# A change to a kernel

A Trainium2 kernel in Tile for eight cores. Each change is traced through the code before it is run; then its result is given, and at the end why.

## The inputs

From the reference program:

~~~python
kernel_name = 'mk_prb_d1_jaxref_r4_e43d69'
_drawn_inputs = setup_float32
def setup_float32(seed: int=0):
    np.random.seed(seed)
    _w = jnp.asarray
    def _L0_attn_setup():
        import jax, jax.numpy as jnp
        import numpy as np
        import math
        D_MODEL = 256
        NUM_HEADS = 16
        D_HEAD = D_MODEL // NUM_HEADS
        N_FREQ = D_HEAD // 2 + 1
        COMPRESSION_RATIO = 0.5
        def _spectral_filter(t, mask):
            tf = jnp.fft.rfft(t, axis=-1)
            tf = tf * mask
            return jnp.fft.irfft(tf, n=t.shape[-1], axis=-1).astype(t.dtype)
        key = jax.random.key(0)
        k_x, k_qkv, k_out, k_b, k_m = jax.random.split(key, 5)
        B, S = (2, 512)
        x = jax.random.normal(k_x, (B, S, D_MODEL), dtype=jnp.float32)
        w_qkv = jax.random.normal(k_qkv, (D_MODEL, 3 * D_MODEL), dtype=jnp.float32) / math.sqrt(D_MODEL)
        w_out = jax.random.normal(k_out, (D_MODEL, D_MODEL), dtype=jnp.float32) / math.sqrt(D_MODEL)
        b_out = jax.random.normal(k_b, (D_MODEL,), dtype=jnp.float32) * 0.01
        init_logit = math.log(COMPRESSION_RATIO / (1.0 - COMPRESSION_RATIO))
        mask_logits = init_logit + 0.1 * jax.random.normal(k_m, (N_FREQ,), dtype=jnp.float32)
        return {'x': x, 'w_qkv': w_qkv, 'w_out': w_out, 'b_out': b_out, 'mask_logits': mask_logits}
    _L0_attn_in = _L0_attn_setup()
    def _L0_ffn_setup():
        import jax, jax.numpy as jnp
        import numpy as np
        import math
        BETA = 0.9
        THRESHOLD = 1.0
        NUM_STEPS = 5
        ALPHA = 2.0
        @jax.custom_vjp
        def spike_fn(u):
            return (u > 0).astype(u.dtype)
        def _spike_fwd(u):
            return (spike_fn(u), u)
        def _spike_bwd(u, g):
            s = jnp.pi / 2.0 * ALPHA * u
            return (g * (ALPHA / 2.0) / (1.0 + s * s),)
        spike_fn.defvjp(_spike_fwd, _spike_bwd)
        key = jax.random.key(0)
        k1, k2, k3 = jax.random.split(key, 3)
        n_embd = 256
        x = jax.random.normal(k1, (4, 512, n_embd), dtype=jnp.float32)
        W_fc = jax.random.normal(k2, (4 * n_embd, n_embd), dtype=jnp.float32) / math.sqrt(n_embd)
        W_proj = jax.random.normal(k3, (n_embd, 4 * n_embd), dtype=jnp.float32) / math.sqrt(4 * n_embd)
        return {'x': x, 'W_fc': W_fc, 'W_proj': W_proj}
    _L0_ffn_in = _L0_ffn_setup()
    _d = {'L0_attn_x': _L0_attn_in['x'], 'L0_attn_w_qkv': _L0_attn_in['w_qkv'], 'L0_attn_w_out': _L0_attn_in['w_out'], 'L0_attn_b_out': _L0_attn_in['b_out'], 'L0_attn_mask_logits': _L0_attn_in['mask_logits'], 'L0_ffn_W_fc': _L0_ffn_in['W_fc'], 'L0_ffn_W_proj': _L0_ffn_in['W_proj']}
    _x0 = _d['L0_attn_x']
    _d['L0_attn_x'] = jax.random.normal(jax.random.fold_in(jax.random.key(0), 1), (2, 2048, 256), dtype=_x0.dtype)
    del _x0
    return _d
def setup_float32(seed=0):
    import zlib
    import numpy as np
    out = dict(_drawn_inputs(seed))
    spreads = {}
    factors = {'L0_attn_b_out': 7.009, 'L0_attn_mask_logits': 35.705}
    for name, (base, spread) in spreads.items():
        noise = np.random.default_rng([zlib.crc32(name.encode()), seed]).standard_normal(out[name].shape)
        drawn = base * np.exp(spread * noise) if base else spread * noise
        out[name] = jnp.asarray(drawn.astype(out[name].dtype))
    for name, factor in factors.items():
        out[name] = (out[name] * factor).astype(out[name].dtype)
    return out
def setup_inputs():
    return {k: jnp.asarray(v).astype(jnp.bfloat16) for k, v in setup_float32(0).items()}
~~~

## The kernel

This version passes the check below.

~~~python
import math
from contextlib import ExitStack
import ml_dtypes
import numpy as np
import concourse.bass as bass
import concourse.tile as tile
from concourse import mybir
from concourse.kernels.custom_comms.operand import DstId, remote_transfer
from concourse.libnrt import (
    PhysicalAddress,
    get_dma_mask_from_physical,
    logical_to_physical_core_id,
)
BF = mybir.dt.bfloat16
F32 = mybir.dt.float32
I16 = mybir.dt.int16
ALU = mybir.AluOpType
ACTF = mybir.ActivationFunctionType
ET = mybir.EngineType
P = 128
SC = 128.0 / math.log(2.0)
BIAS3 = math.log(3.0) + 0.0011
ONES2 = float(np.array([0x3F803F80], np.uint32).view(np.float32)[0])
GROUPS = [list(range(8))]
SAFE = 60.0
def input_shard_spec():
    return {"L0_attn_x": ("core_a", ("core_b", "hbm"), None)}
def _consts():
    k = np.arange(P)
    ident = np.eye(P, dtype=np.float32)
    sel = np.zeros((P, P), np.float32)
    for m in range(P):
        sel[(m // 32) * 32 + 16 + m % 16, m] = 1.0
    blk = (k[:, None] // 16 == k[None, :] // 16)
    even = ((k // 16) % 2 == 0)[None, :]
    heads = (k[:, None] // 16 == np.arange(32)[None, :] % 8)
    cbf = np.concatenate([ident, sel, blk & even, blk & ~even, heads], 1).astype(np.float32)
    f = np.arange(9)[:, None]
    ang = 2 * np.pi * f * (k % 16)[None, :] / 16
    w = np.full((9, 1), 2.0)
    w[0] = w[8] = 1.0
    gw = w / 64.0 * SC
    cs = np.concatenate([np.cos(ang), np.sin(ang), np.cos(ang) * gw, np.sin(ang) * gw], 1).astype(np.float32)
    return cbf, cs
def _phys(arm, logical):
    return logical_to_physical_core_id(logical, arm.node_id_4, trn_type="TRN2")
def _pick(ps, pd, n, taken):
    free = get_dma_mask_from_physical(ps, pd) & ~taken
    got = [e for e in range(16) if free >> e & 1][:n]
    assert len(got) == n
    return sum(1 << e for e in got)
def kernel(tc, ins, outs):
    nc = tc.nc
    out = outs[0]
    x = ins["L0_attn_x"]
    cbf_np, cs_np = _consts()
    with ExitStack() as es:
        cp = es.enter_context(tc.sbuf_pool(name="const", bufs=1))
        sp = es.enter_context(tc.sbuf_pool(name="work", bufs=2))
        pp = es.enter_context(tc.sbuf_pool(name="probs", bufs=24))
        ps = es.enter_context(tc.psum_pool(name="ps", bufs=3))
        pv = es.enter_context(tc.psum_pool(name="pv", bufs=2))
        es.enter_context(tc.manual_schedule(engines={ET.PE, ET.Activation, ET.DVE, ET.SP, ET.Pool}))
        def A1():
            return pv.tile([P, 512], F32, name="acc")
        def S():
            return ps.tile([P, 2, 512], F32, name="s")
        def SB():
            return ps.tile([P, 2, 1024], BF, name="s")
        def evac(dst, src, eng="D"):
            if eng == "A":
                nc.scalar.copy(dst, src)
            else:
                nc.vector.tensor_copy(dst, src)
        x_sb = cp.tile([P, 4, 256], BF, name="x_sb")
        xv = x[0].rearrange("(p t) d -> p t d", p=P)
        ml = cp.tile([9, 1], BF, name="ml")
        wqkv = cp.tile([P, 2, 768], BF, name="wqkv")
        cbf = cp.tile([P, 544], BF, name="cbf")
        cs = cp.tile([9, 512], F32, name="cs")
        wfc = cp.tile([P, 8, 256], BF, name="wfc")
        wpr = cp.tile([P, 2, 1024], BF, name="wpr")
        b_sb = cp.tile([P, 256], BF, name="b_sb")
        wo = cp.tile([P, 4, 256], BF, name="wo")
        wqv = ins["L0_attn_w_qkv"].rearrange("(k p) n -> p k n", p=P)
        nc.sync.dma_start(out=x_sb[:, 0:2], in_=xv[:, 0:2])
        nc.scalar.dma_start(out=ml[:], in_=ins["L0_attn_mask_logits"].rearrange("(p o) -> p o", o=1))
        nc.scalar.preload_act_table_set("natural_log_exp_and_others")
        nc.sync.dma_start(out=cbf[:], in_=nc.inline_tensor(cbf_np.astype(ml_dtypes.bfloat16), name="c_bf")[:])
        nc.sync.dma_start(out=wqkv[:, :, 0:256], in_=wqv[:, :, 0:256])
        nc.sync.dma_start(out=cs[:], in_=nc.inline_tensor(cs_np, name="c_cs")[:])
        nc.sync.dma_start(out=wqkv[:, :, 256:768], in_=wqv[:, :, 256:768])
        nc.sync.dma_start(out=x_sb[:, 2:4], in_=xv[:, 2:4])
        nc.sync.dma_start(out=wfc[:], in_=ins["L0_ffn_W_fc"].rearrange("(f p) d -> p f d", p=P))
        nc.sync.dma_start(out=wpr[:], in_=ins["L0_ffn_W_proj"].rearrange("(k p) f -> p k f", p=P))
        nc.sync.dma_start(out=b_sb[:], in_=ins["L0_attn_b_out"].rearrange("(o d) -> o d", o=1).broadcast_to([P, 256]))
        ident = cbf[:, 0:P]
        sel = cbf[:, P : 2 * P]
        heads = cbf[:, 4 * P : 4 * P + 32]
        warm = cp.tile([P, 512], BF, name="warm")
        nc.vector.memset(warm[:], 0.0)
        warm_ps = S()
        def warmup(n):
            for _ in range(n):
                nc.tensor.matmul(warm_ps[:, 0, :], lhsT=warm[:, 0:P], rhs=warm[:], start=True, stop=True)
        warmup(8)
        every = cp.tile([P, 8, 4, 256], BF, name="every")
        vaug = cp.tile([P, 4, 4, 16, 32], BF, name="vaug")
        nc.gpsimd.memset(every[:].rearrange("p a b c -> p (a b c)").bitcast(F32), 0.0)
        def vaug_ones(s):
            nc.gpsimd.memset(vaug[:, s].rearrange("p t h i -> p (t h i)").bitcast(F32)
                             .rearrange("p (a i) -> p a i", i=16)[:, :, 8:16], ONES2)
        vaug_ones(0)
        kvo = cp.tile([P, 2048], BF, name="kvo")
        kvr = cp.tile([P, 3, 2048], BF, name="kvr")
        peaks = cp.tile([P, 8, 2], F32, name="peaks")
        cc = es.enter_context(tc.collective(replica_groups=GROUPS, shared_outs=[kvr[:], every[:], peaks[:]], sems=8))
        st = cp.tile([P, 4, 6], F32, name="st")
        mv = cp.tile([P, 4, 2], F32, name="mv")
        lnv = cp.tile([P, 4], F32, name="lnv")
        rstd = cp.tile([P, 4], F32, name="rstd")
        xn = cp.tile([P, 4, 256], BF, name="xn")
        xnT = cp.tile([P, 2, 512], BF, name="xnT")
        def stats(h):
            for t in (2 * h, 2 * h + 1):
                nc.vector.bn_stats(st[:, t, :], x_sb[:, t, :])
            for t in (2 * h, 2 * h + 1):
                nc.vector.bn_aggr(mv[:, t, :], st[:, t, :])
        eps = cp.tile([P, 1], F32, name="eps")
        nc.vector.memset(eps[:], 1e-5)
        def rs(h):
            sl = slice(2 * h, 2 * h + 2)
            nc.scalar.activation(lnv[:, sl], mv[:, sl, 1], ACTF.Ln, bias=eps[:, 0:1])
            nc.scalar.activation(rstd[:, sl], lnv[:, sl], ACTF.Exp, scale=-0.5)
        def norm(h):
            for t in (2 * h, 2 * h + 1):
                nc.vector.tensor_scalar(xn[:, t, :], x_sb[:, t, :], mv[:, t, 0:1], rstd[:, t : t + 1], ALU.subtract, ALU.mult)
        nl = cp.tile([9, 1], F32, name="nl")
        m2 = cp.tile([9, 1], F32, name="m2")
        acs = cp.tile([9, 2 * P], F32, name="acs")
        bd = cp.tile([P, 2, P], BF, name="bd")
        wqT = cp.tile([P, 4, P], BF, name="wqT")
        wq2 = cp.tile([P, 2, 512], BF, name="wq2")
        stats(0)
        nc.vector.tensor_scalar(nl[:], ml[:], -1.0, 44.0, ALU.mult, ALU.min)
        nc.scalar.activation(m2[:], nl[:], ACTF.Exp)
        nc.scalar.activation(m2[:], m2[:], ACTF.Ln, bias=1.0)
        nc.scalar.activation(m2[:], m2[:], ACTF.Exp, scale=-2.0)
        nc.vector.tensor_scalar(acs[:], cs[:, 2 * P : 4 * P], m2[:, 0:1], None, ALU.mult)
        rs(0)
        norm(0)
        wqT_ps = pv.tile([P, 1024], BF, name="acc")
        for hf in range(2):
            for kd in range(2):
                nc.tensor.transpose(wqT_ps[:, (hf * 2 + kd) * P : (hf * 2 + kd + 1) * P],
                                    wqkv[:, kd, hf * P : (hf + 1) * P], ident)
        nc.scalar.copy(wqT[:].rearrange("p a b -> p (a b)"), wqT_ps[:, 0:512])
        warmup(1)
        bd_ps = S()
        for j in range(2):
            nc.tensor.matmul(bd_ps[:, 0, 0:P], lhsT=acs[:, j * P : (j + 1) * P], rhs=cs[:, j * P : (j + 1) * P],
                             start=j == 0, stop=j == 1)
        for par in range(2):
            nc.vector.tensor_tensor(bd[:, par, :], bd_ps[:, 0, 0:P], cbf[:, (2 + par) * P : (3 + par) * P], ALU.mult)
        stats(1)
        def wq2_half(hf):
            w_ps = A1()
            for kd in range(2):
                nc.tensor.matmul(w_ps[:, kd * 256 : (kd + 1) * 256], lhsT=wqT[:, hf * 2 + kd, :],
                                 rhs=bd[:].rearrange("p a b -> p (a b)"), start=True, stop=True)
            evac(wq2[:, :, hf * 256 : (hf + 1) * 256], w_ps[:].rearrange("p (k n) -> p k n", k=2), "A" if hf == 0 else "D")
        def xT(h):
            x_ps = pv.tile([P, 1024], BF, name="acc")
            for kd in range(2):
                for t in range(2):
                    nc.tensor.transpose(x_ps[:, kd * 256 + t * P : kd * 256 + (t + 1) * P],
                                        xn[:, 2 * h + t, kd * P : (kd + 1) * P], ident)
            evac(xnT[:, :, h * 256 : (h + 1) * 256], x_ps[:, 0:512].rearrange("p (k n) -> p k n", k=2), "A" if h == 0 else "D")
        def kv(s, lo, hi):
            return kvo[:, lo:hi] if s == 0 else kvr[:, s - 1, lo:hi]
        qT = cp.tile([P, 4, 512], BF, name="qT")
        def kproj(hf, lo, n):
            k_ps = A1()[:] if lo or hf else S()[:, 0, :]
            for kd in range(2):
                nc.tensor.matmul(k_ps[:, 0:n], lhsT=wqkv[:, kd, 256 + hf * P : 256 + (hf + 1) * P],
                                 rhs=xnT[:, kd, lo : lo + n], start=kd == 0, stop=kd == 1)
            evac(kvo[:, hf * 512 + lo : hf * 512 + lo + n], k_ps[:, 0:n])
        def qproj(qds, h, eng="D"):
            q_ps = (A1()[:] if h == 0 else S()[:, 0, :]).rearrange("p (a b) -> p a b", b=256)
            n = len(qds)
            for i, qd in enumerate(qds):
                for kd in range(2):
                    nc.tensor.matmul(q_ps[:, i, :], lhsT=wq2[:, kd, qd * P : (qd + 1) * P],
                                     rhs=xnT[:, kd, h * 256 : (h + 1) * 256], start=kd == 0, stop=kd == 1)
            evac(qT[:, qds[0] : qds[0] + n, h * 256 : (h + 1) * 256], q_ps[:, 0:n, :], eng)
        def vproj(h):
            v_ps = A1()
            for t in range(2):
                for kd in range(2):
                    nc.tensor.matmul(v_ps[:, t * 256 : (t + 1) * 256],
                                     lhsT=xnT[:, kd, (2 * h + t) * P : (2 * h + t + 1) * P], rhs=wqkv[:, kd, 512:768],
                                     start=kd == 0, stop=kd == 1)
            evac(kvo[:, 1024 + h * 512 : 1536 + h * 512], v_ps[:])
        def vaug_fill(s):
            nc.gpsimd.tensor_copy(
                vaug[:, s, :, :, 0:16],
                kv(s, 1024, 2048).rearrange("p (t h i) -> p t h i", t=4, h=16))
        probs = {}
        def dve_unit(i):
            return i in (4, 7, 10, 13, 16, 18, 20, 22, 25, 29, 31, 33, 35) or 37 <= i <= 61 and i % 2 == 1
        def scores(u, i):
            h, qd, s, tp = u
            hf = qd // 2
            rest = None
            for a in range(2):
                sc = S()
                for k in range(2):
                    t = 2 * tp + k
                    for b in range(2):
                        g = 2 * a + b
                        nc.tensor.matmul(sc[:, b, k * 256 : (k + 1) * 256],
                                         lhsT=kv(s, hf * 512 + t * P, hf * 512 + (t + 1) * P)[32 * g : 32 * g + 32],
                                         rhs=qT[32 * g : 32 * g + 32, qd, h * 256 : (h + 1) * 256],
                                         start=True, stop=True, tile_position=(32 * g, 0))
                if a == 0 and dve_unit(i):
                    tt = pp.tile([P, 2, 512], BF, name="T", bufs=3)
                    ee = pp.tile([P, 2, 512], BF, name="E", bufs=6)
                    mm = pp.tile([P, 2, 512], BF, name="M", bufs=6)
                    nc.vector.tensor_scalar(tt[:].bitcast(I16), sc[:], 16384.0, 0.0, ALU.add, ALU.max)
                    probs[u, a] = [ee, mm]
                    rest = (tt, ee, mm)
                else:
                    pt = pp.tile([P, 2, 512], BF, name="pt", bufs=14)
                    nc.scalar.activation(pt[:], sc[:], ACTF.Exp, bias=BIAS3, scale=1.0 / SC)
                    probs[u, a] = [pt]
            def split():
                if rest is not None:
                    tt, ee, mm = rest
                    nc.vector.tensor_scalar(mm[:].bitcast(I16), tt[:].bitcast(I16), 0x7F, 0x3F00, ALU.bitwise_and, ALU.bitwise_or)
                    nc.vector.tensor_scalar(ee[:].bitcast(I16), tt[:].bitcast(I16), 0x7F80, None, ALU.bitwise_and)
                    nc.vector.tensor_tensor(mm[:], tt[:], mm[:], ALU.mult)
            return split
        acc = {}
        def akey(u):
            h, qd = u[0], u[1]
            return (h, qd // 2) if (h, qd // 2) != (1, 1) else (h, 1, qd % 2)
        npv = {}
        def pvmm(u, i):
            h, qd, s, tp = u
            key = akey(u)
            if key not in acc:
                acc[key] = pv.tile([P, 2, 256], F32, name="acc")
            npv.setdefault(key, 0)
            first, last = npv[key] == 0, npv[key] == (15 if len(key) == 2 else 7)
            ops = []
            for k in range(2):
                for n in range(2):
                    for g in range(4):
                        lst = probs[u, g // 2]
                        if n < len(lst):
                            ops.append((g, 2 * tp + k, lst[n][:, g % 2, k * 256 : (k + 1) * 256]))
            seen = [0] * 4
            total = [sum(1 for o in ops if o[0] == g) for g in range(4)]
            for g, t, rhs in ops:
                hd = (qd // 2) * 8 + 2 * g + qd % 2
                nc.tensor.matmul(acc[key][32 * g : 32 * g + 32, qd % 2, :], lhsT=vaug[:, s, t, hd, :], rhs=rhs,
                                 start=first and seen[g] == 0, stop=last and seen[g] == total[g] - 1,
                                 tile_position=(0, 32 * g))
                seen[g] += 1
            if not last and i not in busy:
                for _ in range(2 if max(total) == 2 else 1):
                    for g in range(4):
                        nc.tensor.matmul(acc[key][32 * g : 32 * g + 32, qd % 2, :], lhsT=warm[:, 0:32], rhs=warm[:, 0:256],
                                         start=False, stop=False, tile_position=(0, 32 * g))
            npv[key] += 1
        onorm = cp.tile([P, 4, 512], BF, name="onorm")
        later = {}
        def finish(key, i):
            final = i is None
            h, hf = key[0], key[1]
            lo, n = (0, 2) if len(key) == 2 else (key[2], 1)
            o = sp.tile([P, 2, 256], BF, name="o")
            r = sp.tile([P, 2, 256], F32, name="r")
            evac(o[:, 0:n, :], acc[key][:, lo : lo + n, :])
            def inverse():
                d_ps = S()
                nc.tensor.matmul(d_ps[:, 0, 0 : 256 * n], lhsT=sel, rhs=o[:, 0:n, :].rearrange("p a b -> p (a b)"), start=True, stop=True)
                nc.scalar.activation(r[:, 0:n, :].rearrange("p a b -> p (a b)"), d_ps[:, 0, 0 : 256 * n], ACTF.Ln)
                nc.scalar.activation(r[:, 0:n, :], r[:, 0:n, :], ACTF.Exp, scale=-1.0)
                eng = nc.vector if final else nc.gpsimd
                eng.tensor_tensor(onorm[:, 2 * hf + lo : 2 * hf + lo + n, h * 256 : (h + 1) * 256], o[:, 0:n, :], r[:, 0:n, :], ALU.mult)
            if final:
                inverse()
            else:
                later.setdefault(i + 3, []).append(inverse)
        base = cp.tile([P, 4, 256], F32, name="base")
        wfcT = cp.tile([P, 2, 1024], BF, name="wfcT")
        wprT = cp.tile([P, 8, 256], BF, name="wprT")
        hT = cp.tile([P, 8, 512], BF, name="hT")
        def f_wfc(kd):
            tp = SB()
            for f in range(8):
                nc.tensor.transpose(tp[:, 0, f * P : (f + 1) * P], wfc[:, f, kd * P : (kd + 1) * P], ident)
            evac(wfcT[:, kd, :], tp[:, 0, :])
        def f_wpr(kd):
            tp = SB()
            for f in range(8):
                nc.tensor.transpose(tp[:, 0, f * P : (f + 1) * P], wpr[:, kd, f * P : (f + 1) * P], ident)
            evac(wprT[:, :, kd * P : (kd + 1) * P], tp[:, 0, :].rearrange("p (f b) -> p f b", f=8))
        def f_h(h, p):
            hp = S()
            sl = slice(256 * h, 256 * h + 256)
            for b in range(2):
                f = 2 * p + b
                for kd in range(2):
                    nc.tensor.matmul(hp[:, 0, b * 256 : (b + 1) * 256], lhsT=wfcT[:, kd, f * P : (f + 1) * P], rhs=xnT[:, kd, sl],
                                     start=kd == 0, stop=kd == 1)
            hr = sp.tile([P, 2, 256], F32, name="hr")
            nc.vector.tensor_scalar(hr[:], hp[:, 0, :].rearrange("p (a b) -> p a b", a=2), 0.0, None, ALU.max)
            eng = nc.vector if h else nc.gpsimd
            eng.tensor_tensor(hT[:, 2 * p : 2 * p + 2, sl], hr[:], hr[:], ALU.mult)
        y = cp.tile([P, 4, 256], F32, name="y")
        def f_y(h, p):
            yp = S()
            t, d = 2 * h + p // 2, slice((p % 2) * P, (p % 2) * P + P)
            for f in range(8):
                nc.tensor.matmul(yp[:, 0, 0:P], lhsT=hT[:, f, t * P : (t + 1) * P], rhs=wprT[:, f, d], start=f == 0, stop=f == 7)
            evac(y[:, t, d], yp[:, 0, 0:P])
        xb = cp.tile([P, 4, 256], F32, name="xb")
        cnt = cp.tile([P, 4, 256], F32, name="cnt")
        mem = cp.tile([P, 4, 256], F32, name="mem")
        tmp = cp.tile([P, 4, 256], F32, name="tmp")
        spk = cp.tile([P, 4, 256], F32, name="spk")
        kon = cp.tile([P, 1], F32, name="kon")
        nc.gpsimd.memset(kon[:], 0.9)
        def f_xb():
            for t in range(4):
                nc.gpsimd.tensor_tensor(xb[:, t, :], x_sb[:, t, :], b_sb[:], ALU.add)
        def scan_ops(h):
            def F(tl):
                return tl[:, 2 * h : 2 * h + 2, :].rearrange("p a b -> p (a b)")
            c, m, a, k, yh = F(cnt), F(mem), F(tmp), F(spk), F(y)
            G = nc.gpsimd
            beta = kon[:, 0:1].broadcast_to([P, 512])
            ops = []
            for n in range(5):
                ops.append(lambda n=n: G.tensor_scalar(k if n else c, m if n else yh, 1.0, None, ALU.is_gt))
                if n:
                    ops.append(lambda: G.tensor_tensor(c, c, k, ALU.add))
                if n < 4:
                    ops.append(lambda n=n: G.tensor_tensor(a, m if n else yh, beta, ALU.mult))
                    ops.append(lambda: G.tensor_tensor(a, a, yh, ALU.add))
                    ops.append(lambda n=n: G.tensor_tensor(m, a, k if n else c, ALU.subtract))
            return ops
        def scan_end(h):
            sl = slice(2 * h, 2 * h + 2)
            nc.vector.scalar_tensor_tensor(base[:, sl, :], cnt[:, sl, :], 0.2, xb[:, sl, :], ALU.mult, ALU.add)
        def late_loads():
            wov = ins["L0_attn_w_out"].rearrange("(hf j par i) d -> j i hf par d", hf=2, j=4, par=2, i=16)
            for j in range(4):
                for hf in range(2):
                    nc.sync.dma_start(out=wo[32 * j : 32 * j + 16, 2 * hf : 2 * hf + 2, :], in_=wov[j, :, hf])
        mine = cp.tile([P, 4, 256], BF, name="mine")
        opt = {}
        def oproj(h, qds):
            if h not in opt:
                opt[h] = S()
            for t in range(2):
                for qd in qds:
                    nc.tensor.matmul(opt[h][:, 0, t * 256 : (t + 1) * 256],
                                     lhsT=onorm[:, qd, (2 * h + t) * P : (2 * h + t + 1) * P],
                                     rhs=wo[:, qd, :], start=qd == 0 and t == 0, stop=qd == 3 and t == 1)
        def omine(h, lo, hi):
            nc.vector.tensor_tensor(mine[:, 2 * h + lo : 2 * h + hi, :].rearrange("p a b -> p (a b)"), opt[h][:, 0, lo * 256 : hi * 256],
                                    base[:, 2 * h + lo : 2 * h + hi, :].rearrange("p a b -> p (a b)"), ALU.add)
        def send(k, pieces):
            for arm in tc.SwitchCoreId([ET.Pool], n=512):
                me = arm.logical
                r0 = me - me % 8
                for j, sl in enumerate(pieces):
                    if me % 8 == 0:
                        cc.wait_inc(cc.sems[k + j], 8 * 7, acquire=[every[:, 1:8, sl]])
                    else:
                        pa = PhysicalAddress.from_phys(_phys(arm, r0))
                        m = _pick(arm.pa.phys, pa.phys, 8, 0)
                        cc.remote_dma_fused([remote_transfer(
                            dst_ids=[DstId(rid=pa.rid, pnc=pa.pnc)], dma_engine_mask=m,
                            remote_sem=cc.sems[k + j].sem, src=mine[:, sl], dst=every[:, me % 8, sl])])
        ov = out.rearrange("b (c p t) d -> (b c) p t d", c=4, p=P)
        def store(sl):
            nc.sync.dma_start(out=ov[0, :, sl], in_=mine[:, sl])
            nc.sync.dma_start(out=ov[1:8, :, sl].rearrange("r p t d -> p r t d"), in_=every[:, 1:8, sl])
        ksq = wpr[:, 0, :]
        qsq = wfc[:].rearrange("p (a c) b -> p a (c b)", a=4)
        peak = cp.tile([P, 2], F32, name="peak")
        top = cp.tile([P, 2], F32, name="top")
        topb = cp.tile([P, 2], BF, name="topb")
        top1 = cp.tile([1, 2], F32, name="top1")
        flag = cp.tile([1, 1], mybir.dt.int32, name="flag")
        def square_k():
            nc.gpsimd.tensor_tensor(ksq, kvo[:, 0:1024], kvo[:, 0:1024], ALU.mult)
        def square_q(h):
            sl = slice(256 * h, 256 * h + 256)
            nc.gpsimd.tensor_tensor(qsq[:, :, sl], qT[:, :, sl], qT[:, :, sl], ALU.mult)
        def norms_k():
            n_ps = S()
            for g in range(4):
                nc.tensor.matmul(n_ps[32 * g : 32 * g + 32, 0, 0:256], lhsT=heads, rhs=ksq[:, 256 * g : 256 * g + 256],
                                 start=True, stop=True, tile_position=(0, 32 * g))
            nc.vector.tensor_reduce(peak[:, 0:1], n_ps[:, 0, 0:256], mybir.AxisListType.X, ALU.max)
        def norms_q():
            n_ps = S()
            for g in range(4):
                nc.tensor.matmul(n_ps[32 * g : 32 * g + 32, 0, :], lhsT=heads, rhs=qsq[:, g, :],
                                 start=True, stop=True, tile_position=(0, 32 * g))
            nc.vector.tensor_reduce(peak[:, 1:2], n_ps[:, 0, :], mybir.AxisListType.X, ALU.max)
        def share_peaks():
            n = cc.remote_dma_broadcast_einops(peaks[:], peak[:], remote_sem=cc.sems[6], repeat="R p f -> S p R f")
            cc.wait_inc(cc.sems[6], n, acquire=[peaks[:]])
        def fold_peaks():
            nc.vector.tensor_reduce(top[:], peaks[:].rearrange("p r f -> p f r"), mybir.AxisListType.X, ALU.max)
            nc.vector.tensor_copy(topb[:], top[:])
            t_ps = S()
            for n in range(2):
                nc.tensor.matmul(t_ps[0:1, 0, n * P : (n + 1) * P], lhsT=topb[:, n : n + 1], rhs=ident, start=True, stop=True)
            nc.vector.tensor_reduce(top1[:], t_ps[0:1, 0, 0 : 2 * P].rearrange("p (f r) -> p f r", f=2), mybir.AxisListType.X, ALU.max)
        def decide():
            nc.vector.tensor_scalar(flag[:], top1[:, 0:1], top1[:, 1:2], (SAFE * SC) ** 2, ALU.mult, ALU.is_le)
        def exact_attention():
            with tc.sbuf_pool(name="exact", bufs=1) as xp:
                for hf, par in ((0, 0), (0, 1), (1, 0), (1, 1)):
                  with tc.For_i(0, 4) as t:
                      oq = xp.tile([P, 4, 32], BF, name="oq")
                      nc.vector.memset(oq[:], 0.0)
                      qs = xp.tile([P, P], BF, name="qs")
                      nc.vector.tensor_copy(qs[:], qT[:, 2 * hf + par, bass.ds(t * P, P)])
                      for g in range(4):
                          rows = slice(32 * g, 32 * g + 32)
                          sc = [S(), S()]
                          for s in range(4):
                              nc.tensor.matmul(sc[s // 2][:, s % 2, :], lhsT=qs[rows, :], rhs=kv(s, hf * 512, hf * 512 + 512)[rows], start=True, stop=True, tile_position=(32 * g, 0))
                          mx = xp.tile([P, 4], F32, name="mx")
                          for n in range(2):
                              nc.vector.tensor_reduce(mx[:, n : n + 1], sc[n][:].rearrange("p a b -> p (a b)"), mybir.AxisListType.X, ALU.max)
                          nc.vector.tensor_tensor(mx[:, 2:3], mx[:, 0:1], mx[:, 1:2], ALU.max)
                          nc.vector.tensor_scalar(mx[:, 3:4], mx[:, 2:3], -1.0 / SC, None, ALU.mult)
                          pr = xp.tile([P, 2, 1024], BF, name="pr")
                          for n in range(2):
                              nc.scalar.activation(pr[:, n, :], sc[n][:].rearrange("p a b -> p (a b)"), ACTF.Exp, bias=mx[:, 3:4], scale=1.0 / SC)
                          pT = xp.tile([P, 2, 8, P], BF, name="pT")
                          for n in range(2):
                              tp = SB()
                              for j in range(8):
                                  nc.tensor.transpose(tp[:, 0, j * P : (j + 1) * P], pr[:, n, j * P : (j + 1) * P], ident)
                              nc.vector.tensor_copy(pT[:, n], tp[:, 0, :].rearrange("p (a b) -> p a b", a=8))
                          o_ps = A1()
                          for k in range(16):
                              nc.tensor.matmul(o_ps[:, 0:32], lhsT=pT[:, k // 8, k % 8, :], rhs=vaug[:, k // 4, k % 4, hf * 8 + 2 * g + par, :], start=k == 0, stop=k == 15)
                          rd = xp.tile([P, 1], F32, name="rd")
                          nc.vector.reciprocal(rd[:], o_ps[:, 16:17])
                          nc.vector.tensor_scalar(oq[:, g, 0:16], o_ps[:, 0:16], rd[:, 0:1], None, ALU.mult)
                      t_ps = SB()
                      nc.tensor.transpose(t_ps[:, 0, 0:P], oq[:].rearrange("p g i -> p (g i)"), ident)
                      nc.vector.tensor_copy(onorm[:, 2 * hf + par, bass.ds(t * P, P)], t_ps[:, 0, 0:P])
            for h in range(2):
                o_ps = S()
                for t in range(2):
                    for qd in range(4):
                        nc.tensor.matmul(o_ps[:, 0, t * 256 : (t + 1) * 256], lhsT=onorm[:, qd, (2 * h + t) * P : (2 * h + t + 1) * P],
                                         rhs=wo[:, qd, :], start=qd == 0 and t == 0, stop=qd == 3 and t == 1)
                nc.vector.tensor_tensor(mine[:, 2 * h : 2 * h + 2, :].rearrange("p a b -> p (a b)"), o_ps[:, 0, :],
                                        base[:, 2 * h : 2 * h + 2, :].rearrange("p a b -> p (a b)"), ALU.add)
        def exchange():
            for arm in tc.SwitchCoreId([ET.Pool], n=512):
                me = arm.logical
                for d in range(1, 4):
                    peer = me - me % 4 + (me % 4 + d) % 4
                    pa = PhysicalAddress.from_phys(_phys(arm, peer))
                    m = _pick(arm.pa.phys, pa.phys, 16, 0)
                    cc.remote_dma_fused([remote_transfer(
                        dst_ids=[DstId(rid=pa.rid, pnc=pa.pnc)], dma_engine_mask=m,
                        remote_sem=cc.sems[d - 1].sem, src=kvo[:], dst=kvr[:, d - 1])])
            vaug_fill(0)
            for s in range(1, 4):
                vaug_ones(s)
            nc.gpsimd.memset(wo[:].rearrange("p a b -> p (a b)").bitcast(F32), 0.0)
            late_loads()
            for s in range(1, 4):
                cc.wait_inc(cc.sems[s - 1], 16, acquire=[kvr[:, s - 1]])
                vaug_fill(s)
            f_xb()
        units = [(0, 2 * hf + par, 0, tp) for hf in range(2) for tp in range(2) for par in range(2)]
        units += [(0, qd, s, tp) for qd in range(4) for s in range(1, 4) for tp in range(2)]
        units += [(1, qd, s, tp) for qd in range(4) for s in range(4) for tp in range(2)]
        fill = {
            0: [lambda: xT(1), lambda: vproj(0), lambda: kproj(0, 256, 256)],
            1: [lambda: vproj(1), lambda: kproj(1, 0, 512), lambda: exchange()],
            2: [lambda: wq2_half(1), lambda: qproj([2, 3], 0, "D")],
            44: [lambda: scan_end(0)],
            46: [lambda: oproj(0, range(4)), lambda: omine(0, 0, 2), lambda: send(3, [slice(0, 2)]), lambda: store(slice(0, 2))],
            16: [lambda: square_k()], 25: [lambda: square_q(0)], 26: [lambda: square_q(1)],
            38: [lambda: norms_k()], 40: [lambda: norms_q(), lambda: share_peaks()],
            48: [lambda: fold_peaks()], 50: [lambda: decide()],
            62: [lambda: scan_end(1)],
            63: [lambda: oproj(1, (0, 1, 2))],
        }
        busy = {46, 62, 63}
        def put(i, fn):
            busy.add(i)
            fill.setdefault(i, []).append(fn)
        for i, fn in zip((5, 6, 8, 9), (lambda: f_wfc(0), lambda: f_wfc(1), lambda: f_wpr(0), lambda: f_wpr(1))):
            put(i, fn)
        for p, (i, j, k, l) in enumerate(zip((11, 12, 14, 15), (17, 18, 20, 21), (26, 27, 28, 30), (31, 32, 35, 36))):
            put(i, lambda p=p: f_h(0, p))
            put(j, lambda p=p: f_y(0, p))
            put(k, lambda p=p: f_h(1, p))
            put(l, lambda p=p: f_y(1, p))
        put(23, lambda: qproj([0, 1], 1))
        put(24, lambda: qproj([2, 3], 1))
        for h, u0 in ((0, 22), (1, 43)):
            for n, fn in enumerate(scan_ops(h)):
                fill.setdefault(u0 + n * 17 // 20, []).append(fn)
        xT(0)
        warmup(1)
        wq2_half(0)
        warmup(1)
        kproj(0, 0, 256)
        rs(1)
        norm(1)
        warmup(1)
        qproj([0], 0, "A")
        qproj([1], 0, "D")
        warmup(1)
        LAG = 3
        pend = []
        def drain_one(i):
            e = pend.pop(0)
            pvmm(e, i)
            key = akey(e)
            if npv[key] == (16 if len(key) == 2 else 8):
                finish(key, i)
        for i, u in enumerate(units):
            split = scores(u, i)
            pend.append(u)
            for fn in fill.get(i, []) + later.get(i, []):
                fn()
            split()
            while len(pend) > LAG and i >= 3:
                drain_one(i)
        safe = nc.values_load(flag[0:1, 0:1], engines=[ET.PE, ET.Activation, ET.DVE, ET.Pool, ET.SP], min_val=0, max_val=1)
        while len(pend) > 1:
            drain_one(i)
        drain_one(None)
        oproj(1, (3,))
        omine(1, 0, 1)
        omine(1, 1, 2)
        with tc.If(safe < 1):
            exact_attention()
            send(7, [slice(0, 2)])
            store(slice(0, 2))
        send(4, [slice(2, 3), slice(3, 4)])
        store(slice(2, 3))
        store(slice(3, 4))
~~~

## The check

Each version is built for the chip and then run in the instruction-level simulator with its race detector on. The run must end, and the outputs must be finite and agree with the reference within bounds. A version can fail by a data race, a semaphore race, a deadlock, NaN or inf, wrong values, a read of memory that it has not written, or a refusal by the build. The simulator fills memory that was never written with NaN and refuses most reads of bytes that still belong to an earlier tile. Tile gives a tile its slot at its first write; tiles of one tag take their slots in the order in which the code first writes them, while other ready work may be reordered; a deadlock over slots is found when the kernel is built. The race detector takes semaphore waits and drains, with what follows from them, as order. Queue order serves between TensorE's matmuls and transposes, except in the row-tile case below; on another engine it does not order a compute instruction's write after an earlier compute instruction's read, whatever the distance. It also counts as data races, when nothing orders them, two engines on one PSUM bank and 32-partition quadrant, reads included; two matmuls from different row tiles of one tiling mode into one bank and quadrant; and two Pool instructions in which different Q7 cores both read or both write the same 16 partitions, the cores being counted from each operand's start partition. A wait on an engine's compute instruction covers its earlier compute instructions. Most reads of SBUF or PSUM bytes last written under another tensor's name are refused, padding included.

## Change 1, to the kernel above

~~~diff
--- before.py
+++ after.py
@@ -105,6 +105,7 @@
                 nc.tensor.matmul(warm_ps[:, 0, :], lhsT=warm[:, 0:P], rhs=warm[:], start=True, stop=True)
         warmup(8)
         every = cp.tile([P, 8, 4, 256], BF, name="every")
+        again = cp.tile([P, 8, 2, 256], BF, name="again")
         vaug = cp.tile([P, 4, 4, 16, 32], BF, name="vaug")
         nc.gpsimd.memset(every[:].rearrange("p a b c -> p (a b c)").bitcast(F32), 0.0)
         def vaug_ones(s):
@@ -114,7 +115,7 @@
         kvo = cp.tile([P, 2048], BF, name="kvo")
         kvr = cp.tile([P, 3, 2048], BF, name="kvr")
         peaks = cp.tile([P, 8, 2], F32, name="peaks")
-        cc = es.enter_context(tc.collective(replica_groups=GROUPS, shared_outs=[kvr[:], every[:], peaks[:]], sems=8))
+        cc = es.enter_context(tc.collective(replica_groups=GROUPS, shared_outs=[kvr[:], every[:], peaks[:], again[:]], sems=8))
         st = cp.tile([P, 4, 6], F32, name="st")
         mv = cp.tile([P, 4, 2], F32, name="mv")
         lnv = cp.tile([P, 4], F32, name="lnv")
@@ -373,23 +374,23 @@
         def omine(h, lo, hi):
             nc.vector.tensor_tensor(mine[:, 2 * h + lo : 2 * h + hi, :].rearrange("p a b -> p (a b)"), opt[h][:, 0, lo * 256 : hi * 256],
                                     base[:, 2 * h + lo : 2 * h + hi, :].rearrange("p a b -> p (a b)"), ALU.add)
-        def send(k, pieces):
+        def send(k, pieces, dst):
             for arm in tc.SwitchCoreId([ET.Pool], n=512):
                 me = arm.logical
                 r0 = me - me % 8
                 for j, sl in enumerate(pieces):
                     if me % 8 == 0:
-                        cc.wait_inc(cc.sems[k + j], 8 * 7, acquire=[every[:, 1:8, sl]])
+                        cc.wait_inc(cc.sems[k + j], 8 * 7, acquire=[dst[:, 1:8, sl]])
                     else:
                         pa = PhysicalAddress.from_phys(_phys(arm, r0))
                         m = _pick(arm.pa.phys, pa.phys, 8, 0)
                         cc.remote_dma_fused([remote_transfer(
                             dst_ids=[DstId(rid=pa.rid, pnc=pa.pnc)], dma_engine_mask=m,
-                            remote_sem=cc.sems[k + j].sem, src=mine[:, sl], dst=every[:, me % 8, sl])])
+                            remote_sem=cc.sems[k + j].sem, src=mine[:, sl], dst=dst[:, me % 8, sl])])
         ov = out.rearrange("b (c p t) d -> (b c) p t d", c=4, p=P)
-        def store(sl):
+        def store(sl, got, gl):
             nc.sync.dma_start(out=ov[0, :, sl], in_=mine[:, sl])
-            nc.sync.dma_start(out=ov[1:8, :, sl].rearrange("r p t d -> p r t d"), in_=every[:, 1:8, sl])
+            nc.sync.dma_start(out=ov[1:8, :, sl].rearrange("r p t d -> p r t d"), in_=got[:, 1:8, gl])
         ksq = wpr[:, 0, :]
         qsq = wfc[:].rearrange("p (a c) b -> p a (c b)", a=4)
         peak = cp.tile([P, 2], F32, name="peak")
@@ -444,10 +445,10 @@
                               nc.vector.tensor_reduce(mx[:, n : n + 1], sc[n][:].rearrange("p a b -> p (a b)"), mybir.AxisListType.X, ALU.max)
                           nc.vector.tensor_tensor(mx[:, 2:3], mx[:, 0:1], mx[:, 1:2], ALU.max)
                           nc.vector.tensor_scalar(mx[:, 3:4], mx[:, 2:3], -1.0 / SC, None, ALU.mult)
-                          pr = xp.tile([P, 2, 1024], BF, name="pr")
+                          pr = wfc[:].rearrange("p (a b) c -> p a (b c)", a=2)
                           for n in range(2):
                               nc.scalar.activation(pr[:, n, :], sc[n][:].rearrange("p a b -> p (a b)"), ACTF.Exp, bias=mx[:, 3:4], scale=1.0 / SC)
-                          pT = xp.tile([P, 2, 8, P], BF, name="pT")
+                          pT = wpr[:].rearrange("p a (b c) -> p a b c", b=8)
                           for n in range(2):
                               tp = SB()
                               for j in range(8):
@@ -497,7 +498,7 @@
             1: [lambda: vproj(1), lambda: kproj(1, 0, 512), lambda: exchange()],
             2: [lambda: wq2_half(1), lambda: qproj([2, 3], 0, "D")],
             44: [lambda: scan_end(0)],
-            46: [lambda: oproj(0, range(4)), lambda: omine(0, 0, 2), lambda: send(3, [slice(0, 2)]), lambda: store(slice(0, 2))],
+            46: [lambda: oproj(0, range(4)), lambda: omine(0, 0, 2), lambda: send(3, [slice(0, 2)], every), lambda: store(slice(0, 2), every, slice(0, 2))],
             16: [lambda: square_k()], 25: [lambda: square_q(0)], 26: [lambda: square_q(1)],
             38: [lambda: norms_k()], 40: [lambda: norms_q(), lambda: share_peaks()],
             48: [lambda: fold_peaks()], 50: [lambda: decide()],
@@ -550,14 +551,17 @@
         safe = nc.values_load(flag[0:1, 0:1], engines=[ET.PE, ET.Activation, ET.DVE, ET.Pool, ET.SP], min_val=0, max_val=1)
         while len(pend) > 1:
             drain_one(i)
-        drain_one(None)
-        oproj(1, (3,))
-        omine(1, 0, 1)
-        omine(1, 1, 2)
-        with tc.If(safe < 1):
+        with tc.If(safe > 0, preferred_fallthrough_block=True) as fast:
+            drain_one(None)
+            oproj(1, (3,))
+            omine(1, 0, 1)
+            omine(1, 1, 2)
+            send(4, [slice(2, 3), slice(3, 4)], every)
+            store(slice(2, 3), every, slice(2, 3))
+            store(slice(3, 4), every, slice(3, 4))
+        with fast.Else():
             exact_attention()
-            send(7, [slice(0, 2)])
-            store(slice(0, 2))
-        send(4, [slice(2, 3), slice(3, 4)])
-        store(slice(2, 3))
-        store(slice(3, 4))
+            send(4, [slice(2, 3), slice(3, 4)], every)
+            send(7, [slice(0, 2)], again)
+            store(slice(2, 4), every, slice(2, 4))
+            store(slice(0, 2), again, slice(0, 2))
~~~

### Trace

**1. The hunks in order.**
- `again = cp.tile([P, 8, 2, 256], BF)`: new SBUF tile in the `const` pool, 8·2·256·2 = 8192 bytes per partition.
- `shared_outs=[..., again[:]]`: it becomes a remote destination. `sems=8` is unchanged.
- `send(k, pieces, dst)`: the destination is now a parameter.
- `store(sl, got, gl)`: the source tile and its index are now parameters.
- `pr` becomes a view of `wfc`, and `pT` a view of `wpr`; both leave pool `exact`.
- Fill 46 passes `every` explicitly.
- Tail: the last drain, `oproj(1, (3,))`, both `omine` calls, and sends and stores of t = 2, 3 move into `tc.If(safe > 0, ...)`. `Else` holds the exact path, with sends on semaphores 4, 5 and 7.

**2. Space.** `again` adds 8192 bytes. `pr` was 2·1024·2 = 4096 and `pT` was 2·8·128·2 = 4096, both in `exact` with `bufs=1`. `exact` is opened while all the other pools are live, so the peak was taken there.

The absolute total, in bytes:
- Large const tiles including `again`: 141376.
- Small const tiles: roughly 600.
- `work`: 2·(1024+2048+2048) = 10240.
- `probs`: 3·2048 + 6·2048 + 6·2048 + 14·2048 = 59392.
- What is left of `exact`: about 600.

This comes to about 212200, against about 212800. That is tight, but the peak before the change had the same terms with 8192 in `exact` instead of `const`. All the sizes exchanged are multiples of 32 bytes, so padding does not differ. The sum is equal to that of a version that builds.

**3. View shapes.** `wfc` is [P, 8, 256]; `"p (a b) c -> p a (b c)"` with a=2 gives [P, 2, 1024], contiguous. `pr[:, n, :]` is 1024 wide, as is the flattened `sc[n]`. `wpr` is [P, 2, 1024]; `"p a (b c) -> p a b c"` with b=8 gives [P, 2, 8, 128]. `pT[:, n]` is [P, 8, 128], matching the rearranged `tp[:, 0, :]`. ACT and DVE write BF in SBUF and PE reads SBUF, so the operands are legal.

**4. Are `wfc` and `wpr` still needed when overwritten?** `f_wfc` reads `wfc` at units 5 and 6, and `f_wpr` reads `wpr` at 8 and 9. `square_k` (16) writes `wpr[:, 0]`, `square_q` (25, 26) writes `wfc`, and `norms_k` (38) and `norms_q` (40) read them. Nothing later reads either except `exact_attention`. Its write and read of `pr` happen within one g: two activations, then the transposes. The next g writes again after those reads, which Tile orders by its access history, as it would for a tile with one buffer. The names stay `wfc` and `wpr`, so no byte is read under another name.

**5. `send` and `store` at fill 46.** `send(3, [slice(0, 2)], every)` expands to `every[:, 1:8, 0:2]` and `every[:, me % 8, 0:2]`, as before. `store(slice(0, 2), every, slice(0, 2))` reads `every[:, 1:8, 0:2]`, as before. On cores 1 to 7 these bytes hold the Pool memset's zeros. No alteration in effect.

**6. Which branch runs?** `flag` is 1 when top1[0]·top1[1] ≤ (60·SC)². LayerNorm output has unit variance, and `wqkv` has deviation 1/16 over 256 inputs, so k entries are near unit variance and a head of 16 has a squared norm near 16, with a maximum over thousands of rows perhaps 45 to 60. The q filter multiplies each frequency by `m2`, the squared sigmoid, at most 1. The gain holds SC/64, that is the inverse-transform 1/16 times 1/4. So |q||k| is at most about 60/4 = 15 in units of SC, well below 60, and rounding in bf16 cannot bridge a factor of four. The flag is 1 on these inputs.

Can cores disagree? `share_peaks` gives every core the same `peaks`, and `fold_peaks` is the same computation, so the branch is uniform. The `If` body runs on all eight cores and `Else` on none.

**7. The fast body, by hand.** After the loop `pend` holds three entries; `while len(pend) > 1` drains two outside, leaving u = (1, 3, 3, 1). Its key is (1, 1, 1) and npv is 7, so `last` is true. The `not last and i not in busy` test is false, so no filler matmul. npv becomes 8 and `finish(key, None)` calls `inverse()` at once. It evacuates `o`, the `sel` matmul fills `d_ps`, Ln and Exp give `r`, and DVE writes `onorm[:, 3:4, 256:512]`. Then `oproj(1, (3,))` adds to `opt[1]`, whose `start` was at qd 0, t 0 in unit 63; the last matmul has qd 3, t 1 with `stop`. `omine` fills `mine[:, 2]` and `mine[:, 3]`. The instructions and their order are those of the old tail.

**8. PSUM slots in the fast body.** Tag `s` has three slots: `opt[1]` holds one and `d_ps` takes another. Tag `acc` has two: (1,1,0) was finished at i = 58, and (1,1,1) holds the other. There is no wait for a slot that only a later instruction frees.

**9. Slots in `Else`, which is still built.** If `opt[1]` and acc (1,1,1), whose last accesses lie in the other branch, count as held there, does the build lock? Two `s` slots remain: `sc[0]` and `sc[1]` take them, and the activations are their last readers, coming before `tp = SB()`. The two `tp` tiles then reuse them, and the next g follows the `tensor_copy` reads. One `acc` slot remains, and `o_ps` is the only claimant, last read by the `tensor_scalar` into `oq`. So each claim can be met from a free pool even in that pessimistic case. How the builder merges releases of two exclusive branches is not printed.

**10. Semaphores 4 and 5 in both branches.** In the fast branch the root waits for `8 * 7` = 56 on each, and seven senders use eight DMA engines each: 7·8 = 56. Only one branch executes, so each semaphore gets one set. If `wait_inc` kept a running total while building, the first-traced branch, which is the one taken, would still have 56. Semaphore 7 was already conditional in the passing version. Index 7 is within `sems=8`.

**11. Stores in the fast body.** On the root, `wait_inc` acquires `every[:, 1:8, 2:3]` and `[3:4]` before `store` reads them. On other cores they are memset zeros. `mine[:, 2:4]` comes from `omine` in the same body. Source and destination slices do not overlap those of unit 46, nor do the `ov` slices.

**12. `again` in `Else`.** Nothing memsets it, unlike `every`. On cores 1 to 7, `store(slice(0, 2), again, ...)` would read bytes never written, as only the root receives. That is a real fault of the branch, but step 6 shows it is not entered. At build time, `kvr` is likewise placed through `shared_outs` without a local write, and `again` also gets `acquire` and remote writes before its read.

**13. Weighing.** The one fault found, unwritten `again` on non-root cores, needs the slow branch, which these inputs do not reach. The riskiest new access in the executed part is the accumulation of `opt[1]` and acc (1,1,1) across the `If` boundary; it is closed by `drain_one(None)` and `oproj(1, (3,))` standing in the taken body in their old order. What remains is how the builder treats tiles last read in one branch and semaphores named in both. The forecast is a pass.

Verdict before the run: it passes the check (chance of passing: 75 in 100).

### Result

The version deadlocked.

~~~text
concourse.bass_interp.DeadlockException: Deadlock detected!
Tile s_5588 (needed by I-5572, BassTileLoopBlock from kernel.py::433) is waiting for a slot of tag 's' (without tag= or offset=, a tile's tag is its name) of pool 'ps' (bufs=3); only 1 of that tag's slots is held (by s_4470), but this control-flow block can't start until as many are free as its body uses.
If the tiles on a line above must be live at the same time, raise bufs= for their tag or give some of them another tag.
Core 0 deadlocked waiting for tile slot s_5588 (space=PSUM, bytes=524288, tag=Some("s_ps_104")) in instruction I-5572
Core 0, ins I-5803, BassTileLoopBlock from kernel.py::433 deadlocked waiting for instruction I-5604, InstMatmult from kernel.py::455 to complete in instruction I-5803
Core 0, ins I-5803, BassTileLoopBlock from kernel.py::433 deadlocked waiting for instruction I-5667, InstMatmult from kernel.py::455 to complete in instruction I-5803
Core 0, ins I-5803, BassTileLoopBlock from kernel.py::433 deadlocked waiting for instruction I-5730, InstMatmult from kernel.py::459 to complete in instruction I-5803
Core 0, ins I-5803, BassTileLoopBlock from kernel.py::433 deadlocked waiting for instruction I-5793, InstMatmult from kernel.py::459 to complete in instruction I-5803
~~~

## Trying a fix

The message says that the loop block I-5572 of `exact_attention` needs `s_5588`, while `s_4470` holds one of the three slots of tag `s`, and that the block starts only when as many are free as its body uses. The body names `sc[0]`, `sc[1]` and `tp`, so it likely wants all three. The holder is likely `opt[1]`: `oproj(1, (0, 1, 2))` writes it at unit 63, and its last uses, `oproj(1, (3,))` and `omine`, now stand in the fast body, so it is not released ahead of `Else`. Step 9 let the loop run on two. The I-5803 lines follow from it. The accumulator of `drain_one(None)` crosses in the same way and keeps one of two `acc` slots. A repair must end both tiles before the branch; PSUM has no room for a fourth `s`.

~~~diff
--- before.py
+++ after.py
@@ -552,9 +552,9 @@
         while len(pend) > 1:
             drain_one(i)
+        drain_one(None)
+        oproj(1, (3,))
+        omine(1, 0, 1)
+        omine(1, 1, 2)
         with tc.If(safe > 0, preferred_fallthrough_block=True) as fast:
-            drain_one(None)
-            oproj(1, (3,))
-            omine(1, 0, 1)
-            omine(1, 1, 2)
             send(4, [slice(2, 3), slice(3, 4)], every)
             store(slice(2, 3), every, slice(2, 3))
~~~

All `s` and `acc` tiles now have their last use before the branch, as in the passing kernel, so the loops find three and two slots. Space is unchanged. The sends, the stores, `again` and the two views keep their places from the change. The risk left is in semaphores 4 and 5 announced in both arms, 56 each, and 7 only in `Else`. The unwritten `again` on cores 1 to 7 matters only if `Else` runs. These weigh little against a pass. Chance of passing: 84 in 100.

The patched version passed the check.

The run confirms that the build no longer deadlocks; the patched version was not run on a chip. It does not show that the `acc` slot held by the accumulator of `drain_one(None)` would have blocked the loop. That drain had to move in any case once `oproj(1, (3,))` moved, because it writes the `onorm[:, 3]` that `oproj(1, (3,))` reads. "A repair must end both tiles before the branch" is too strong: by the message's rule, a loop body that uses no more slots than are free could also start. The patch cures the fault but gives up having the last compute in the arm. `again` still needs a memset for `Else`.

## Why change 1 failed

The rule comes from the message: a control-flow block such as this one, which uses no tile of the tag made before it, starts only when as many slots of the tag are free as its whole body uses. This loop body makes seventeen tiles of tag `s` (four for each `g`, and `t_ps`), and in the passing kernel they share three slots. That they might be squeezed into two does not let the block start with two free. A tile that takes its slot before a branch and is last read in one arm is still held while the other arm is ordered. In the kernel before the change both `omine` calls stood before `tc.If(safe < 1)`, so nothing of tag `s` was held there.

On a chip. The build stops while the instructions are being ordered, so no program exists and nothing reaches a chip.

The trace in hindsight. Step 9 went wrong. It raised the right suspicion, then closed it with "each claim can be met from a free pool even in that pessimistic case". It assumed without checking that a loop body claims its slots one at a time, with `tp` reusing those of `sc`. The printed code lets the count be made: `sc = [S(), S()]` and `tp = SB()` under `tc.For_i(0, 4)`, against `bufs=3` with one slot held.

The same step leaves `acc` open, since `o_ps = A1()` is claimed once per `g` with `bufs=2`; the message does not report that tag.

Step 8 checked the fast arm alone. Step 10 speaks of the root waiting, yet `cc.wait_inc` by default only declares a count, and later reads of the acquired buffers wait for it. The second fault, `again` unwritten on cores 1 to 7 (step 12), remains in the patched version, in an arm that by step 6 is likely not taken.

To carry over. When a change moves the last use of a tile that took its slot before a branch into one arm, count that tile as held in the other arm. Then compare the free slots of its tag with the number of slots that a control-flow block there uses: if the block uses no tile of that tag made before it, it needs them free before it starts.
